# Moving the hidden-state half-swap DMAs from the sync queue to the scalar queue, and deepening the two digit rings by one slot each

A Trainium2 kernel in raw Bass, reviewed for correctness before it was run.

## The reference

~~~python
import numpy as np
import jax
import jax.numpy as jnp
def _softmax(x, axis=-1):
    return jax.nn.softmax(x, axis=axis)
def _gelu(x):
    return jax.nn.gelu(x, approximate=True)
def _silu(x):
    return jax.nn.silu(x)
def _sigmoid(x):
    return jax.nn.sigmoid(x)
def _layernorm(x, axis=-1, eps=1e-05):
    m = jnp.mean(x, axis=axis, keepdims=True)
    v = jnp.var(x, axis=axis, keepdims=True)
    return (x - m) / jnp.sqrt(v + eps)
def _scatter_add(tgt, idx, src, axis=0):
    return tgt.at[idx].add(src)
def _segment_sum(src, seg, n):
    return jax.ops.segment_sum(src, seg, n)
kernel_name = 'mk_rec_standalone_d1_rec_r8_b161b8'
def setup_inputs(seed: int=0):
    np.random.seed(seed)
    _w = jnp.asarray
    def _rec_inputs():
        import jax
        import jax.numpy as jnp
        _rk = jax.random.key(seed)
        r_goby_idx = jax.random.randint(jax.random.fold_in(_rk, 1), (2048,), 0, 100, jnp.int32)
        r_is_indel = jax.random.randint(jax.random.fold_in(_rk, 2), (2048,), 0, 2, jnp.int32)
        r_matches_ref = jax.random.randint(jax.random.fold_in(_rk, 3), (2048,), 0, 2, jnp.int32)
        r_from_seq = jax.random.randint(jax.random.fold_in(_rk, 4), (2048, 64), 0, 85, jnp.int32)
        r_to_seq = jax.random.randint(jax.random.fold_in(_rk, 5), (2048, 64), 0, 85, jnp.int32)
        r_count_fwd = jax.random.randint(jax.random.fold_in(_rk, 6), (2048,), 28, 99994, jnp.int32)
        r_count_rev = jax.random.randint(jax.random.fold_in(_rk, 7), (2048,), 22, 12498, jnp.int32)
        r_nwf_numbers = jax.random.randint(jax.random.fold_in(_rk, 8), (11, 2048, 32), 0, 100, jnp.int32)
        r_nwf_freqs = jax.random.randint(jax.random.fold_in(_rk, 9), (11, 2048, 32), 0, 1000, jnp.int32)
        return (r_goby_idx, r_is_indel, r_matches_ref, r_from_seq, r_to_seq, r_count_fwd, r_count_rev, r_nwf_numbers, r_nwf_freqs)
    r_goby_idx, r_is_indel, r_matches_ref, r_from_seq, r_to_seq, r_count_fwd, r_count_rev, r_nwf_numbers, r_nwf_freqs = _rec_inputs()
    def _L0_rec_setup():
        import jax, jax.numpy as jnp
        import numpy as np
        B = 512
        LS = 64
        LN = 32
        FM = [0, 0, 1, 1, 2, 2, 3, 3, 4, 5, 5]
        def lstm_last(x, Wx, Wh, b):
            Bs, H = (x.shape[0], Wh.shape[0])
            def step(carry, xt):
                h, c = carry
                g = xt @ Wx + h @ Wh + b
                i, f, gg, o = jnp.split(g, 4, axis=-1)
                c = jax.nn.sigmoid(f) * c + jax.nn.sigmoid(i) * jnp.tanh(gg)
                h = jax.nn.sigmoid(o) * jnp.tanh(c)
                return ((h, c), None)
            init = (jnp.zeros((Bs, H), x.dtype), jnp.zeros((Bs, H), x.dtype))
            (h, _), _ = jax.lax.scan(step, init, jnp.swapaxes(x, 0, 1))
            return h
        key = jax.random.key(seed)
        ks = jax.random.split(key, 24)
        s = 0.1
        inp = {}
        inp['goby_idx'] = jax.random.randint(ks[0], (B,), 0, 100)
        inp['is_indel'] = jax.random.randint(ks[1], (B,), 0, 2)
        inp['matches_ref'] = jax.random.randint(ks[2], (B,), 0, 2)
        inp['from_seq'] = jax.random.randint(ks[3], (B, LS), 0, 85)
        inp['to_seq'] = jax.random.randint(ks[4], (B, LS), 0, 85)
        inp['count_fwd'] = jax.random.randint(ks[5], (B,), 0, 12500)
        inp['count_rev'] = jax.random.randint(ks[6], (B,), 0, 12500)
        inp['nwf_numbers'] = jax.random.randint(ks[7], (11, B, LN), 0, 100)
        inp['nwf_freqs'] = jax.random.randint(ks[8], (11, B, LN), 0, 1000)
        inp['goby_emb'] = jax.random.normal(ks[9], (100, 4)) * s
        inp['bool_emb'] = jax.random.normal(ks[10], (2, 2)) * s
        inp['count_emb'] = jax.random.normal(ks[11], (12500, 5)) * s
        inp['base_emb'] = jax.random.normal(ks[12], (85, 6)) * s
        inp['seq_Wx'] = jax.random.normal(ks[13], (6, 256)) * s
        inp['seq_Wh'] = jax.random.normal(ks[14], (64, 256)) * s
        inp['seq_b'] = jnp.zeros((256,))
        inp['nwf_num_emb'] = jax.random.normal(ks[15], (6, 1000, 4)) * s
        inp['nwf_freq_emb'] = jax.random.normal(ks[16], (6, 1000, 4)) * s
        inp['nwf_Wx'] = jax.random.normal(ks[17], (6, 8, 32)) * s
        inp['nwf_Wh'] = jax.random.normal(ks[18], (6, 8, 32)) * s
        inp['nwf_b'] = jnp.zeros((6, 32))
        inp['reduce_W'] = jax.random.normal(ks[19], (234, 64)) * s
        inp['reduce_b'] = jnp.zeros((64,))
        return inp
    _L0_rec_all = _L0_rec_setup()
    _L0_rec_in = {k: v for k, v in _L0_rec_all.items() if k in ('goby_emb', 'bool_emb', 'count_emb', 'base_emb', 'seq_Wx', 'seq_Wh', 'seq_b', 'nwf_num_emb', 'nwf_freq_emb', 'nwf_Wx', 'nwf_Wh', 'nwf_b', 'reduce_W', 'reduce_b')}
    del _L0_rec_all
    return {'r_goby_idx': r_goby_idx, 'r_is_indel': r_is_indel, 'r_matches_ref': r_matches_ref, 'r_from_seq': r_from_seq, 'r_to_seq': r_to_seq, 'r_count_fwd': r_count_fwd, 'r_count_rev': r_count_rev, 'r_nwf_numbers': r_nwf_numbers, 'r_nwf_freqs': r_nwf_freqs, 'L0_rec_goby_emb': _L0_rec_in['goby_emb'], 'L0_rec_bool_emb': _L0_rec_in['bool_emb'], 'L0_rec_count_emb': _L0_rec_in['count_emb'], 'L0_rec_base_emb': _L0_rec_in['base_emb'], 'L0_rec_seq_Wx': _L0_rec_in['seq_Wx'], 'L0_rec_seq_Wh': _L0_rec_in['seq_Wh'], 'L0_rec_seq_b': _L0_rec_in['seq_b'], 'L0_rec_nwf_num_emb': _L0_rec_in['nwf_num_emb'], 'L0_rec_nwf_freq_emb': _L0_rec_in['nwf_freq_emb'], 'L0_rec_nwf_Wx': _L0_rec_in['nwf_Wx'], 'L0_rec_nwf_Wh': _L0_rec_in['nwf_Wh'], 'L0_rec_nwf_b': _L0_rec_in['nwf_b'], 'L0_rec_reduce_W': _L0_rec_in['reduce_W'], 'L0_rec_reduce_b': _L0_rec_in['reduce_b']}
def reference(r_goby_idx, r_is_indel, r_matches_ref, r_from_seq, r_to_seq, r_count_fwd, r_count_rev, r_nwf_numbers, r_nwf_freqs, L0_rec_goby_emb, L0_rec_bool_emb, L0_rec_count_emb, L0_rec_base_emb, L0_rec_seq_Wx, L0_rec_seq_Wh, L0_rec_seq_b, L0_rec_nwf_num_emb, L0_rec_nwf_freq_emb, L0_rec_nwf_Wx, L0_rec_nwf_Wh, L0_rec_nwf_b, L0_rec_reduce_W, L0_rec_reduce_b):
    import jax
    import jax.numpy as jnp
    def _L0_rec_ref(goby_emb, bool_emb, count_emb, base_emb, seq_Wx, seq_Wh, seq_b, nwf_num_emb, nwf_freq_emb, nwf_Wx, nwf_Wh, nwf_b, reduce_W, reduce_b, goby_idx, is_indel, matches_ref, from_seq, to_seq, count_fwd, count_rev, nwf_numbers, nwf_freqs):
        import jax, jax.numpy as jnp
        import numpy as np
        B = 512
        LS = 64
        LN = 32
        FM = [0, 0, 1, 1, 2, 2, 3, 3, 4, 5, 5]
        def lstm_last(x, Wx, Wh, b):
            Bs, H = (x.shape[0], Wh.shape[0])
            def step(carry, xt):
                h, c = carry
                g = xt @ Wx + h @ Wh + b
                i, f, gg, o = jnp.split(g, 4, axis=-1)
                c = jax.nn.sigmoid(f) * c + jax.nn.sigmoid(i) * jnp.tanh(gg)
                h = jax.nn.sigmoid(o) * jnp.tanh(c)
                return ((h, c), None)
            init = (jnp.zeros((Bs, H), x.dtype), jnp.zeros((Bs, H), x.dtype))
            (h, _), _ = jax.lax.scan(step, init, jnp.swapaxes(x, 0, 1))
            return h
        fm = jnp.array(FM)
        m_from = lstm_last(base_emb[from_seq], seq_Wx, seq_Wh, seq_b)
        m_to = lstm_last(base_emb[to_seq], seq_Wx, seq_Wh, seq_b)
        def enc(ne, fe, Wx, Wh, b, nums, fr):
            x = jnp.concatenate([ne[nums], fe[fr]], axis=-1)
            return lstm_last(x, Wx, Wh, b)
        nwf = jax.vmap(enc)(nwf_num_emb[fm], nwf_freq_emb[fm], nwf_Wx[fm], nwf_Wh[fm], nwf_b[fm], nwf_numbers, nwf_freqs)
        nwf = jnp.swapaxes(nwf, 0, 1).reshape(goby_idx.shape[0], 11 * 8)
        feats = jnp.concatenate([goby_emb[goby_idx], bool_emb[is_indel], bool_emb[matches_ref], m_from, m_to, count_emb[count_fwd], count_emb[count_rev], nwf], axis=-1)
        return jax.nn.relu(feats @ reduce_W + reduce_b)
    y = _L0_rec_ref(L0_rec_goby_emb, L0_rec_bool_emb, L0_rec_count_emb, L0_rec_base_emb, L0_rec_seq_Wx, L0_rec_seq_Wh, L0_rec_seq_b, L0_rec_nwf_num_emb, L0_rec_nwf_freq_emb, L0_rec_nwf_Wx, L0_rec_nwf_Wh, L0_rec_nwf_b, L0_rec_reduce_W, L0_rec_reduce_b, r_goby_idx, r_is_indel, r_matches_ref, r_from_seq, r_to_seq, r_count_fwd, r_count_rev, r_nwf_numbers, r_nwf_freqs)
    return y
_drawn_inputs = setup_inputs
def setup_inputs(seed=0):
    import zlib
    import numpy as np
    out = dict(_drawn_inputs(seed))
    spreads = {'L0_rec_seq_b': (0.0, 0.1), 'L0_rec_nwf_b': (0.0, 0.1), 'L0_rec_reduce_b': (0.0, 0.1)}
    factors = {}
    for name, (base, spread) in spreads.items():
        noise = np.random.default_rng([zlib.crc32(name.encode()), seed]).standard_normal(out[name].shape)
        drawn = base * np.exp(spread * noise) if base else spread * noise
        out[name] = jnp.asarray(drawn.astype(out[name].dtype))
    for name, factor in factors.items():
        out[name] = (out[name] * factor).astype(out[name].dtype)
    return out
~~~

## The kernel before

This version passed the check below.

Parts that the change does not touch are left out, as marked.

~~~python
from contextlib import ExitStack
import numpy as np
import concourse.bass as bass
from concourse import mybir
F32 = mybir.dt.float32
BF16 = mybir.dt.bfloat16
I32 = mybir.dt.int32
I16 = mybir.dt.int16
ALU = mybir.AluOpType
ACT = mybir.ActivationFunctionType
P = 128
B = 2048
SLOTS = B // P
LANES = P
SEQ_T, NWF_T = 64, 32
SEQ_H, SEQ_E, VOCAB = 64, 6, 85
NWF_H, NWF_E, NWF_ROWS = 8, 8, 1000
FEATURES = 11
COLS = FEATURES * LANES
SETS = [(0, 2), (2, 2), (4, 2), (6, 2), (8, 1), (9, 2)]
NSETS = len(SETS)
OUT = 64
CH = 512
CELLS = []
for _r in range(NWF_T + 1):
    for _p in range(2):
        if _r < NWF_T:
            CELLS += [("seq", 2 * _r + _p, 0), ("seq", 2 * _r + _p, 1)]
        if _r:
            CELLS.append(("nwf", _r - 1, _p))
NCELLS = len(CELLS)
NUMBER = {x: n for n, x in enumerate(CELLS)}
NWF_AT = [(0, 512), (1024, 192)]
SEGMENTS = [([(0, 0, 256), (1, 256, 256)], [(2, 0, 256), (3, 256, 256)]),
            ([(4, 0, 128), (5, 128, 64)], [(5, 0, 192)])]
GATES = [(2, ACT.Tanh), (0, ACT.Sigmoid), (1, ACT.Sigmoid), (3, ACT.Sigmoid)]
FORGET = 2
PAIRS = []
for _m, (_f, _n) in enumerate(SETS):
    if _n == 2:
        PAIRS += [[(_ty, _m, (0, 1)), (_ty, _m, (2, 3))] for _ty in range(2)]
    else:
        PAIRS.append([(_ty, _m, (0, 1, 2, 3)) for _ty in range(2)])
NPAIRS = len(PAIRS)
ALL_PAIRS = NPAIRS * NWF_T
SET_LAST = [max(j for j, pair in enumerate(PAIRS) if pair[0][1] == m) for m in range(NSETS)]
STORED = [[0, 1, 2, 3, 5, 4], [4, 0, 1, 2, 3, 5]]
def set_at(ty, m):
    return sum(SETS[k][1] for k in STORED[ty][:STORED[ty].index(m)])
def stored_pair(j):
    ty, m, quads = PAIRS[j][0]
    return (FEATURES * ty + set_at(ty, m)) // 2
PAIRS_AT = [[] for _ in CELLS]
SETS_AT = [[] for _ in CELLS]
for _r in range(NWF_T):
    _j = NPAIRS * _r
    _share = [3, 3, 3, 2] if _r == 0 else [2, 2, 2, 2, 2, 1]
    _first = NUMBER["seq", 2 * _r, 0]
    for _k, _n in enumerate(_share):
        PAIRS_AT[_first + _k] = list(range(_j, _j + _n))
        _j += _n
        SETS_AT[_first + _k + 1] += [(_r, m) for m in range(NSETS)
                                     if _j - _n <= NPAIRS * _r + SET_LAST[m] < _j]
AHEAD, X_RING = 2, 3
LOW_RING, HIGH_RING, HOT_RING, KEPT_RING = 3, 4, 2, 4
def later_seq(n):
    kind, step, k = CELLS[n]
    s = 2 * step + k + AHEAD
    return s if kind == "seq" and s < 2 * SEQ_T else None
LAST = NCELLS - 1
LAST_SEQ = NUMBER["seq", SEQ_T - 1, 1]
USES = [("sx", _s) for _s in range(AHEAD)]
for _n in range(NCELLS):
    USES += [("x", _r, _m) for _r, _m in SETS_AT[_n]]
    USES += [("gate", _n, 0), ("gate", _n, 1), ("gate", _n, 3)]
    if later_seq(_n) is not None:
        USES.append(("sx", later_seq(_n)))
    if _n == LAST_SEQ + 1:
        USES.append(("small",))
USE = {x: n for n, x in enumerate(USES)}
LOW_BASE, LOW_BITS = 128.0, 0x4300
HIGH_BASE, HIGH_BITS = 2.0, 0x4000
SMALL_DIMS = 19
REST = FEATURES * NWF_H + SMALL_DIMS
X_ROWS = 9 * SEQ_E
C_ID, C_RED, C_DIAG, C_LOW, C_HIGH, C_SEQ, C_XP, C_BP, C_ALL = 0, 128, 192, 256, 257, 258, 259, 262, 265
def at_least(eng, sem, value):
    if value > 0:
        eng.wait_ge(sem, value)
def build(nc, goby_idx, is_indel, matches_ref, from_seq, to_seq, count_fwd, count_rev, numbers, freqs,
          goby_emb, bool_emb, count_emb, base_emb, seq_Wx, seq_Wh, seq_b, num_emb, freq_emb,
          nwf_Wx, nwf_Wh, nwf_b, reduce_W, reduce_b, consts, out):
    ctx = ExitStack()
    with ctx:
        def sb(name, shape, dt, stack=ctx):
            return stack.enter_context(nc.sbuf_tensor(name, shape, dt))
        def sem(name):
            return ctx.enter_context(nc.semaphore(name))
        low_dram = nc.dram_tensor("low_digits", [NWF_T, 2 * FEATURES, 4, CH], BF16, kind="Internal").ap()
        high_dram = nc.dram_tensor("high_digits", [NWF_T, FEATURES, 4, 2, CH], BF16, kind="Internal").ap()
        tok_dram = nc.dram_tensor("seq_tokens", [SEQ_T, SLOTS // 2, 2, 2, LANES], BF16, kind="Internal").ap()
        h_dram = nc.dram_tensor("last_h", [SLOTS, NWF_H, COLS], F32, kind="Internal").ap()
        cst = sb("cst", [P, C_ALL], F32)
        seq_wh = sb("seq_wh", [P, 4, SEQ_H], F32)
        seq_wx = sb("seq_wx", [P, 4, SEQ_H], BF16)
        seq_out_w = sb("seq_out_w", [P, OUT], F32)
        nwf_w = sb("nwf_w", [P, 2, NSETS, 4, 64], F32)
        nwf_bias = sb("nwf_bias", [P, NSETS * 4, 8, 8], BF16)
        ones = sb("ones", [P, CH], BF16)
        tab = sb("tab", [P, 3, 2 * NSETS, 32], BF16)
        seq_tab = sb("seq_tab", [P, 64], BF16)
        rest_w = sb("rest_w", [REST, OUT], F32)
        small_rows = sb("small_rows", [P, SLOTS, 32], F32)
        few_idx = sb("few_idx", [P, 5, SLOTS], I32)
        nwf_rows = sb("nwf_rows", [P, NSETS * 4, 8], F32)
        bias_f = sb("bias_f", [P, NSETS * 32], F32)
        prep = ExitStack()
        nidx = FEATURES * SLOTS * NWF_T
        nwf_in = [sb(f"nwf_in{k}", [P, nidx], I32, prep) for k in range(2)]
        seq_in = [sb(f"seq_in{k}", [P, SLOTS * SEQ_T], I32, prep) for k in range(2)]
        near = sb("near", [P, nidx], I16, prep)
        wrap = sb("wrap", [P, nidx], I16, prep)
        dig = [sb(f"dig{k}", [P, nidx], BF16, prep) for k in range(2)]
        turned = [sb(f"turned{k}", [P, nidx], BF16, prep) for k in range(2)]
        ident_bf = sb("ident_bf", [P, P], BF16, prep)
        NT = 2 * NSETS + 1
        tab_f = sb("tab_f", [P, NT, 32], F32, prep)
        tab_r = sb("tab_r", [P, NT, 32], F32, prep)
        tab_p = sb("tab_p", [P, 3, NT, 32], BF16, prep)
        XB = 4 * SEQ_H + NSETS * 32
        xb_f = sb("xb_f", [P, XB], F32, prep)
        xb_r = sb("xb_r", [P, XB], F32, prep)
        xb_p = sb("xb_p", [P, 3, XB], BF16, prep)
        xb_s = sb("xb_s", [P, XB], F32, prep)
        xb_t = sb("xb_t", [P, XB], F32, prep)
        few_in = sb("few_in", [P, 5, SLOTS], I32, prep)
        few_f = sb("few_f", [P, 5, SLOTS], F32, prep)
        tp = [prep.enter_context(nc.psum_tensor(f"tp{n}", [P, 4, LANES], BF16)) for n in range(4)]
        s_cst = sem("s_cst")
        s_few = sem("s_few")
        s_in = [sem(f"s_in{k}") for k in range(4)]
        s_zero = sem("s_zero")
        s_weights = sem("s_weights")
        s_rows = sem("s_rows")
        s_tables = sem("s_tables")
        s_late = sem("s_late")
        s_gather = sem("s_gather")
        s_few_idx = sem("s_few_idx")
        s_small_set = sem("s_small_set")
        s_digits = sem("s_digits")
        s_turned = sem("s_turned")
        s_evicted = sem("s_evicted")
        s_stored = [sem(f"s_stored{k}") for k in range(2)]
        s_chain = sem("s_chain")
        PASSES = [(0, "seq"), (1, "seq"), (2, "low"), (2, "high"), (3, "low"), (3, "high")]
        GROUPS = [2] * 2 + [FEATURES] * 4
        STORES = [2] * 2 + [4, 8] * 2
        groups_before = [sum(GROUPS[:n]) for n in range(len(PASSES) + 1)]
        def stores_before(n):
            return sum(STORES[m] for m in range(n) if m % 2 == n % 2)
        def turned_at(n, grp):
            flat = turned[n % 2][:, :]
# ... lines 163 to 167 left out
        def store_pass(sp, n):
            k, kind = PASSES[n]
            half = turned[n % 2]
            sp.wait_ge(s_evicted, groups_before[n + 1])
            if kind == "seq":
                for odd in range(2):
                    sp.dma_start(tok_dram[:, :, k, odd, :], half[64 * odd:64 * odd + 64, 0:8 * LANES]
                                 .rearrange("p (h l) -> p h l", h=8)).then_inc(s_stored[n % 2], 16)
            else:
                for r in range(4):
                    rows = half[32 * r:32 * r + 32, :]
                    if kind == "low":
                        sp.dma_start(low_dram[:, FEATURES * (k - 2):FEATURES * (k - 1), r, :],
# ... lines 181 to 218 left out
        SMALL = [(n, s) for n in range(5) for s in range(SLOTS)]
        EARLY = 36
        LATE = 4
        with nc.Block() as block:
# ... lines 223 to 248 left out
            @block.scalar
            def _(act):
                for n, (k, kind) in enumerate(PASSES):
                    if n >= 2:
                        act.wait_ge(s_stored[n % 2], 16 * stores_before(n))
                    for grp in range(GROUPS[n]):
                        at = groups_before[n] + grp
                        act.wait_ge(s_turned, at + 1)
                        nc.scalar.copy(turned_at(n, grp), tp[at % 4][:, :, :]).then_inc(s_evicted, 1)
            @block.gpsimd
# ... lines 259 to 351 left out
        seq_hot = sb("seq_hot", [P, 2, 4 * CH], BF16, work)
        low = sb("low", [P, LOW_RING, 2, 4 * CH], BF16, work)
        high = sb("high", [P, HIGH_RING, 2, CH], BF16, work)
        hot = sb("hot", [P, HOT_RING, 2, 4 * CH], BF16, work)
        kept = sb("kept", [P, KEPT_RING, 2, CH], F32, work)
        gates = {g: sb(f"gate{g}", [P, 2, 2 * CH], F32, work) for g in (0, 1, 3)}
        ig = sb("ig", [P, 2, 2 * CH], F32, work)
# ... lines 359 to 364 left out
        ab = [work.enter_context(nc.psum_tensor(f"ab{n}", [P, 2, CH], F32)) for n in range(2)]
        f_ps = work.enter_context(nc.psum_tensor("f_ps", [P, 2, CH], F32))
        e_ps = work.enter_context(nc.psum_tensor("e_ps", [P, 2, CH], F32))
# ... lines 368 to 372 left out
        f_done = sem("f_done")
        low_here = [sem(f"low_here{n}") for n in range(LOW_RING)]
        high_here = [sem(f"high_here{n}") for n in range(HIGH_RING)]
        hot_ready = sem("hot_ready")
        looked_up = sem("looked_up")
# ... lines 378 to 381 left out
        tanh_ready = sem("tanh_ready")
        h_ready = sem("h_ready")
        h_swapped = {("seq", 0): sem("h_swapped_s0"), ("seq", 1): sem("h_swapped_s1"),
                     ("nwf", 0): sem("h_swapped_n0"), ("nwf", 1): sem("h_swapped_n1")}
# ... lines 386 to 392 left out
        def width(n):
            kind, _, k = CELLS[n]
            return CH if kind == "seq" else NWF_AT[k][1]
        def h_blocks(n):
            kind, _, k = CELLS[n]
            return seq_h[:, k, :, :] if kind == "seq" else nwf_h[k][:, :, :]
# ... lines 399 to 418 left out
        def seq_lookup(pe, s):
# ... lines 420 to 426 left out
            last.then_inc(ab_ready, 1)
        def seq_store_x(act, s):
            act.wait_ge(ab_ready, USE["sx", s] + 1)
            nc.scalar.copy(seq_x[:, s % X_RING, :, :], ab[USE["sx", s] % 2][:, :, :]).then_inc(ab_done, 1)
        def load_pair(sp, p):
            step, j = divmod(p, NPAIRS)
            k = stored_pair(j)
            at_least(sp, hot_ready, p - LOW_RING + 1)
            sp.dma_start(low[:, p % LOW_RING, :, :],
                         low_dram[step:step + 1, 2 * k:2 * k + 2, :, :].rearrange("t u r c -> t u (r c)")
                         .to_broadcast([P, 2, 4 * CH])).then_inc(low_here[p % LOW_RING], 16)
            at_least(sp, kept_ready, p - HIGH_RING + 1)
            for g in range(4):
                sp.dma_start(high[32 * g:32 * g + 32, p % HIGH_RING, :, :].rearrange("p u c -> p (u c)"),
                             high_dram[step, k, g:g + 1, :, :].rearrange("g u c -> g (u c)")
                             .to_broadcast([32, 2 * CH])).then_inc(high_here[p % HIGH_RING], 16)
        def compare_pair(dve, p):
            at_least(dve, low_here[p % LOW_RING], 16 * (p // LOW_RING + 1))
            at_least(dve, looked_up, p - HOT_RING + 1)
            nc.vector.tensor_scalar(hot[:, p % HOT_RING, :, :].rearrange("p u c -> p (u c)"),
                                    low[:, p % LOW_RING, :, :].rearrange("p u c -> p (u c)"),
                                    cst[:, C_LOW:C_LOW + 1], None, ALU.is_equal).then_inc(hot_ready, 1)
        def look_up(pe, p):
            at_least(pe, hot_ready, p + 1)
            at_least(pe, kept_ready, p)
            for i, (ty, m, _) in enumerate(PAIRS[p % NPAIRS]):
                for part in range(3):
                    for g in range(4):
                        last = nc.tensor.matmul(e_ps[32 * g:32 * g + 32, i, :], tab[:, part, 2 * m + ty, :],
                                                hot[:, p % HOT_RING, i, g * CH:(g + 1) * CH],
                                                start=(part == 0), stop=(part == 2))
            last.then_inc(looked_up, 1)
        def keep_wanted(dve, p):
            at_least(dve, high_here[p % HIGH_RING], 4 * 16 * (p // HIGH_RING + 1))
            at_least(dve, looked_up, p + 1)
            if p >= KEPT_RING:
                r, j = divmod(p - KEPT_RING, NPAIRS)
                dve.wait_ge(ab_ready, USE["x", r, PAIRS[j][0][1]] + 1)
            nc.vector.scalar_tensor_tensor(out=kept[:, p % KEPT_RING, :, :].rearrange("p u c -> p (u c)"),
                                           in0=high[:, p % HIGH_RING, :, :].rearrange("p u c -> p (u c)"),
                                           scalar=cst[:, C_HIGH:C_HIGH + 1],
                                           in1=e_ps[:, :, :].rearrange("p u c -> p (u c)"),
                                           op0=ALU.is_equal, op1=ALU.mult).then_inc(kept_ready, 1)
        def set_input(pe, r, m):
# ... lines 471 to 476 left out
            for ty, k, q, p, i in units:
                last = nc.tensor.matmul(to[32 * q:32 * q + 32, 0, 0:n], cst[:, C_RED + 32 * ty:C_RED + 32 * ty + 32],
                                        kept[:, (NPAIRS * r + p) % KEPT_RING, i, k * n:(k + 1) * n],
                                        start=(ty == 0), stop=(ty == 1))
            last.then_inc(ab_ready, 1)
        def store_x(act, r, m):
            f, count = SETS[m]
            what = ("x", r, m)
            act.wait_ge(ab_ready, USE[what] + 1)
            nc.scalar.copy(nwf_x[:, r % 2, f * LANES:(f + count) * LANES],
                           ab[USE[what] % 2][:, 0, 0:count * LANES]).then_inc(ab_done, 1)
        def gate(pe, n, g):
            kind, step, k = CELLS[n]
            place = GATES[g][0]
            h = h_blocks(n)
            if g == 0:
                if kind == "seq":
                    ab_is_done(pe, ("sx", 2 * step + k))
                else:
                    ab_is_done(pe, ("x", step, 3 if k == 0 else 5))
                if step:
                    at_least(pe, h_ready, NUMBER[kind, step - 1, k] + 1)
                    at_least(pe, h_swapped[kind, k], 32 * step)
            if g == FORGET:
                at_least(pe, c_ready, n)
                bank = f_ps
            else:
                bank = begin_use(pe, ("gate", n, g))
            def tiles(lhs, rhs_p, rhs_q, cols_p, cols_q, start, stop):
                for block, rhs, cols, swap in ((0, rhs_p, cols_p, 0), (1, rhs_q, cols_q, 1)):
                    if rhs is None:
                        continue
                    for half in range(2):
                        rows = slice(64 * half, 64 * half + 64)
                        to = 64 * (half ^ swap)
                        last = nc.tensor.matmul(bank[to:to + 64, block, cols], lhs(half, block), rhs(rows),
                                                start=start, stop=stop)
                return last
            if kind == "seq":
                x = seq_x[:, (2 * step + k) % X_RING, :, :]
                every = slice(0, CH)
                tiles(lambda half, block: seq_wx[64 * half:64 * half + 64, place, :],
                      lambda rows: x[rows, 0, :], lambda rows: x[rows, 1, :], every, every, True, False)
                last = tiles(lambda half, block: seq_wh[64 * half:64 * half + 64, place, :],
                             lambda rows: h[rows, 0, :], lambda rows: h[rows, 2, :], every, every, False, True)
            else:
                at, w = NWF_AT[k]
                x = nwf_x[:, step % 2, :]
                ps, qs = SEGMENTS[k]
                for i in range(max(len(ps), len(qs))):
                    both = [s[i] if i < len(s) else None for s in (ps, qs)]
                    cols = [slice(s[1], s[1] + s[2]) if s else None for s in both]
                    def of(view, block):
                        if both[block] is None:
                            return None
                        return lambda rows: view(rows, block, both[block][1], both[block][2])
                    def bias_rhs(rows, block, a, c):
                        return ones[rows, 0:c]
                    def x_rhs(rows, block, a, c):
                        return x[rows, at + w * block + a:at + w * block + a + c]
                    def h_rhs(rows, block, a, c):
                        return h[rows, 2 * block, a:a + c]
                    tiles(lambda half, block: nwf_bias[64 * half:64 * half + 64, 4 * both[block][0] + place, :, :]
                          .rearrange("p s u -> p (s u)"),
                          of(bias_rhs, 0), of(bias_rhs, 1), cols[0], cols[1], True, False)
                    tiles(lambda half, block: nwf_w[64 * half:64 * half + 64, 1 - half, both[block][0], place, :],
                          of(x_rhs, 0), of(x_rhs, 1), cols[0], cols[1], False, False)
                    last = tiles(lambda half, block: nwf_w[64 * half:64 * half + 64, half, both[block][0], place, :],
                                 of(h_rhs, 0), of(h_rhs, 1), cols[0], cols[1], False, True)
            last.then_inc(f_ready if g == FORGET else ab_ready, 1)
        def activate(act, n, g):
            w = width(n)
            what = ("gate", n, g)
            act.wait_ge(ab_ready, USE[what] + 1)
            at_least(act, h_ready if g == 3 else ig_ready, n - 1)
            nc.scalar.activation(gates[g][:, n % 2, 0:2 * w].rearrange("p (b c) -> p b c", b=2),
                                 ab[USE[what] % 2][:, :, 0:w], GATES[g][1]).then_inc(ab_done, 1)
        def activate_f(act, n):
            w = width(n)
            act.wait_ge(f_ready, n + 1)
            nc.scalar.activation(f_ps[:, :, 0:w], f_ps[:, :, 0:w], GATES[FORGET][1]).then_inc(f_done, 1)
        def input_product(pool, n):
            w = 2 * width(n)
            ab_is_done(pool, ("gate", n, 1))
            at_least(pool, c_ready, n - 1)
            nc.gpsimd.tensor_tensor(ig[:, n % 2, 0:w], gates[0][:, n % 2, 0:w], gates[1][:, n % 2, 0:w],
                                    ALU.mult).then_inc(ig_ready, 1)
        def by_blocks(view, n):
            return view.rearrange("p (b c) -> p b c", b=2)
        def scale_c(dve, n):
            w = width(n)
            if n == 0:
                dve.wait_ge(state_set, 1)
            dve.wait_ge(f_done, n + 1)
            nc.vector.tensor_tensor(f_ps[:, :, 0:w], by_blocks(c_of(n), n), f_ps[:, :, 0:w],
                                    ALU.mult).then_inc(c_scaled, 1)
        def add_c(dve, n):
            w = width(n)
            dve.wait_ge(c_scaled, n + 1)
            dve.wait_ge(ig_ready, n + 1)
            nc.vector.tensor_tensor(by_blocks(c_of(n), n), by_blocks(ig[:, n % 2, 0:2 * w], n), f_ps[:, :, 0:w],
                                    ALU.add).then_inc(c_ready, 1)
        def tanh_of(act, n):
            w = 2 * width(n)
            at_least(act, c_ready, n + 1)
            at_least(act, h_ready, n - 1)
            nc.scalar.activation(tanh_c[:, n % 2, 0:w], c_of(n), ACT.Tanh).then_inc(tanh_ready, 1)
        def new_h(pool, n):
            w = 2 * width(n)
            at_least(pool, tanh_ready, n + 1)
            ab_is_done(pool, ("gate", n, 3))
            nc.gpsimd.tensor_tensor(h_blocks(n)[:, 0:2, :].rearrange("p b c -> p (b c)"),
                                    gates[3][:, n % 2, 0:w], tanh_c[:, n % 2, 0:w], ALU.mult).then_inc(h_ready, 1)
        def swap_h(sp, n):
            kind, _, k = CELLS[n]
            sp.wait_ge(h_ready, n + 1)
            for half in range(2):
                sp.dma_start(h_blocks(n)[64 * half:64 * half + 64, 2, :],
                             h_blocks(n)[64 - 64 * half:128 - 64 * half, 1, :]).then_inc(h_swapped[kind, k], 16)
        def place_nwf_w(dve, z, part):
            src = slice(64 * part, 64 * part + 64)
            row = 64 * (part ^ z)
            nc.vector.tensor_tensor(
                nwf_w[row:row + 64, z, :, :, :].rearrange("p m g (s u) -> p (m g) s u", u=8),
                nwf_rows[src, :, None, :].to_broadcast([64, NSETS * 4, 8, 8]),
                cst[src, None, C_DIAG:C_DIAG + 64].rearrange("p o (s u) -> p o s u", u=8)
                .to_broadcast([64, NSETS * 4, 8, 8]), ALU.mult).then_inc(nwf_w_ready, 1)
        def load_later(sp, p):
            if p < ALL_PAIRS:
                load_pair(sp, p)
        def regroup_h(queue, part):
            kind, step, k = "nwf", NWF_T - 1, part
            at, w = NWF_AT[k]
            queue.wait_ge(h_ready, NUMBER[kind, step, k] + 1)
            queue.wait_ge(h_swapped[kind, k], 32 * NWF_T)
            for block in range(2):
                queue.dma_start(h_dram[:, :, at + w * block:at + w * (block + 1)].rearrange("s u c -> (s u) c"),
                                nwf_h[k][:, 2 * block, :]).then_inc(h_in_dram[k], 16)
            queue.wait_ge(h_in_dram[k], 32)
            for j in range(at // LANES, (at + 2 * w) // LANES):
                queue.dma_start(rest[NWF_H * j:NWF_H * j + NWF_H, :, :],
                                h_dram[:, :, j * LANES:(j + 1) * LANES].rearrange("s u b -> u s b")
                                ).then_inc(rest_here, 16)
        with nc.Block() as block:
            @block.sync
            def _(sp):
                for s in range(2):
                    load_tokens(sp, s)
                for p in range(LOW_RING):
                    load_pair(sp, p)
                for dst, src in late_dmas:
                    sp.dma_start(dst, src).then_inc(s_late, 16)
                for s in range(2, 4):
                    load_tokens(sp, s)
                for n in range(NCELLS):
                    if n >= 2:
                        swap_h(sp, n - 2)
                    for p in PAIRS_AT[n]:
                        load_later(sp, p + LOW_RING)
                    s = later_seq(n)
                    if s is not None and s + 2 < 2 * SEQ_T:
                        load_tokens(sp, s + 2)
                swap_h(sp, LAST - 1)
                swap_h(sp, LAST)
                ab_is_done(sp, ("small",))
                for s in range(4):
                    sp.dma_start(rest[FEATURES * NWF_H:REST, s::4, :],
                                 small[32 * s:32 * s + SMALL_DIMS, :].rearrange("d (q b) -> d q b", q=4)
                                 ).then_inc(rest_here, 16)
                for part in range(2):
                    regroup_h(sp, part)
                for z in range(2):
                    sp.wait_ge(y_ready, z + 1)
                    sp.dma_start(out.rearrange("(b s) o -> b s o", s=SLOTS)[:, 8 * z:8 * z + 8, :],
                                 y[:, 8 * z:8 * z + 8, :]).then_inc(y_stored, 16)
                sp.wait_ge(y_stored, 32)
            @block.vector
            def _(dve):
                nc.vector.tensor_copy(nwf_bias[:, :, :, :],
                                      bias_f[:, :].rearrange("p (c u) -> p c u", u=8)[:, :, None, :]
                                      .to_broadcast([P, NSETS * 4, 8, 8])).then_inc(nwf_w_ready, 1)
                for s in range(AHEAD):
                    seq_compare(dve, s)
                compare_pair(dve, 0)
                for n in range(NCELLS):
                    if n < 4:
                        place_nwf_w(dve, *divmod(n, 2))
                    pairs = PAIRS_AT[n]
                    for p in pairs[:-1]:
                        keep_wanted(dve, p)
                        compare_pair(dve, p + 1)
                    if len(pairs) == 1:
                        keep_wanted(dve, pairs[0])
                    if pairs and pairs[-1] + 1 < ALL_PAIRS:
                        compare_pair(dve, pairs[-1] + 1)
                    if later_seq(n) is not None:
                        seq_compare(dve, later_seq(n))
                    if len(pairs) > 1:
                        keep_wanted(dve, pairs[-1])
                    scale_c(dve, n)
                    add_c(dve, n)
                for z in range(2):
                    dve.wait_ge(y_summed, z + 1)
                    nc.vector.tensor_scalar(y[:, 8 * z:8 * z + 8, :].rearrange("b s o -> b (s o)"), e_ps[:, z, :],
                                            0.0, None, ALU.max).then_inc(y_ready, 1)
            @block.gpsimd
            def _(pool):
                nc.gpsimd.memset(seq_h[:, :, :, :], 0.0)
                nc.gpsimd.memset(seq_c[:, :, :], 0.0)
                for k in range(2):
                    nc.gpsimd.memset(nwf_h[k][:, :, :], 0.0)
                    last = nc.gpsimd.memset(nwf_c[k][:, :], 0.0)
                last.then_inc(state_set, 1)
                for n in range(NCELLS):
                    if later_seq(n) is not None:
                        pool.wait_ge(seq_hot_ready, later_seq(n) + 1)
                    input_product(pool, n)
                    if n:
                        new_h(pool, n - 1)
                    gather_small(pool, SMALL[EARLY + LATE * n:EARLY + LATE * (n + 1)])
                new_h(pool, LAST)
            @block.scalar
            def _(act):
                for s in range(AHEAD):
                    seq_store_x(act, s)
                for n in range(NCELLS):
                    for r, m in SETS_AT[n]:
                        store_x(act, r, m)
                    activate(act, n, 0)
                    if n:
                        tanh_of(act, n - 1)
                    activate(act, n, 1)
                    activate_f(act, n)
                    activate(act, n, 3)
                    if later_seq(n) is not None:
                        seq_store_x(act, later_seq(n))
                    if n == LAST_SEQ + 1:
                        act.wait_ge(ab_ready, USE[("small",)] + 1)
                        act.wait_ge(hot_ready, ALL_PAIRS)
                        nc.scalar.copy(small, ab[USE[("small",)] % 2][:, 0, :]).then_inc(ab_done, 1)
                tanh_of(act, LAST)
            @block.tensor
            def _(pe):
                for s in range(AHEAD):
                    seq_lookup(pe, s)
                pe.wait_ge(state_set, 1)
                for n in range(NCELLS):
                    if n == NUMBER["nwf", 0, 0]:
                        pe.wait_ge(nwf_w_ready, 5)
                    pairs = PAIRS_AT[n]
                    for p in pairs[:1]:
                        look_up(pe, p)
                    for r, m in SETS_AT[n]:
                        set_input(pe, r, m)
                    gate(pe, n, 0)
                    for p in pairs[1:-1]:
                        look_up(pe, p)
                    gate(pe, n, 1)
                    gate(pe, n, FORGET)
                    if len(pairs) > 1:
                        look_up(pe, pairs[-1])
                    gate(pe, n, 3)
                    if later_seq(n) is not None:
                        seq_lookup(pe, later_seq(n))
                    if n == LAST_SEQ + 1:
                        pe.wait_ge(s_gather, 16 * len(SMALL))
                        to = begin_use(pe, ("small",))
                        rows = small_rows[:, :, :].rearrange("b s d -> b (s d)")
                        for q in range(4):
                            last = nc.tensor.transpose(to[:, 0, q * LANES:(q + 1) * LANES], rows[:, q * P:(q + 1) * P],
                                                       cst[:, C_ID:C_ID + P])
                        last.then_inc(ab_ready, 1)
                y_ps = [e_ps[:, z, :].rearrange("b (s o) -> b s o", s=8) for z in range(2)]
                pe.wait_ge(s_late, 16 * len(late_dmas))
                pe.wait_ge(h_ready, LAST_SEQ + 1)
                for k in range(2):
                    pe.wait_ge(h_swapped["seq", k], 32 * SEQ_T)
                for s in range(SLOTS):
                    k, block, at = s // 8, 2 * (s % 8 // 4), s % 4 * LANES
                    nc.tensor.matmul(y_ps[s // 8][:, s % 8, :], seq_h[:, k, block, at:at + LANES], seq_out_w[:, :],
                                     start=(s % 8 == 0), stop=False, skip_group_check=True)
                pe.wait_ge(rest_here, 16 * (4 + FEATURES))
                for s in range(SLOTS):
                    last = nc.tensor.matmul(y_ps[s // 8][:, s % 8, :], rest[:, s, :], rest_w[:, :],
                                            start=False, stop=(s % 8 == 7), skip_group_check=True)
                    if s % 8 == 7:
                        last.then_inc(y_summed, 1)
        work.close()
def constants():
    c = np.zeros((P, C_ALL), np.float32)
    c[:, C_ID:C_ID + P] = np.eye(P, dtype=np.float32)
    p = np.arange(P)
    quarter, high, dim = p // 32, (p % 32) // 4, p % 4
    for ty in range(2):
        c[p, C_RED + 32 * ty + 8 * quarter + 4 * ty + dim] = 1.0
    c[:, C_DIAG:C_DIAG + 64] = (p[:, None] % 64) // 8 == np.arange(64)[None, :] // 8
    c[:, C_LOW] = LOW_BASE + p
    c[:, C_HIGH] = HIGH_BASE * 2.0 ** high
    c[:, C_SEQ] = np.where(p < VOCAB, p, -1)
    row = p % 64
    for j in range(3):
        c[:, C_XP + j] = (row // (3 * SEQ_E) == j) * (row < X_ROWS) + (row == X_ROWS + j)
        c[:, C_BP + j] = row == j
    return c
_INS = ["r_goby_idx", "r_is_indel", "r_matches_ref", "r_from_seq", "r_to_seq", "r_count_fwd", "r_count_rev",
        "r_nwf_numbers", "r_nwf_freqs", "L0_rec_goby_emb", "L0_rec_bool_emb", "L0_rec_count_emb",
        "L0_rec_base_emb", "L0_rec_seq_Wx", "L0_rec_seq_Wh", "L0_rec_seq_b", "L0_rec_nwf_num_emb",
        "L0_rec_nwf_freq_emb", "L0_rec_nwf_Wx", "L0_rec_nwf_Wh", "L0_rec_nwf_b", "L0_rec_reduce_W",
        "L0_rec_reduce_b"]
def kernel(**inputs):
    import concourse.bacc as bacc
    from concourse.bass_utils import run_bass_kernel_spmd
    nc = bacc.Bacc("TRN2", target_bir_lowering=False, num_devices=1)
    arrays, args = {}, []
    for name in _INS:
        a = np.ascontiguousarray(inputs[name])
        arrays[f"in_{name}"] = a
        args.append(nc.dram_tensor(f"in_{name}", a.shape, mybir.dt.from_np(a.dtype), kind="ExternalInput").ap())
    c = constants()
    arrays["in_consts"] = c
    args.append(nc.dram_tensor("in_consts", c.shape, F32, kind="ExternalInput").ap())
    args.append(nc.dram_tensor("out_y", (B, OUT), F32, kind="ExternalOutput").ap())
    build(nc, *args)
    r = run_bass_kernel_spmd(nc, [arrays], core_ids=[0])
    return r.results[0]["out_y"]
~~~

## The change

The change takes the small DMAs that exchange the upper and lower halves of each new hidden state off the sync queue, where they sat among the large digit and token loads, and issues them from the scalar engine. They go just before the third gate's activation, which already waits for the same `h_ready` value, so the wait should cost the scalar engine nothing extra. With the sync queue left to loads, `LOW_RING` and `HIGH_RING` grow from 3 and 4 to 4 and 5 so that digits are fetched further ahead.

~~~diff
--- before.py
+++ after.py
@@ -61,9 +61,9 @@
         _j += _n
         SETS_AT[_first + _k + 1] += [(_r, m) for m in range(NSETS)
                                      if _j - _n <= NPAIRS * _r + SET_LAST[m] < _j]
 AHEAD, X_RING = 2, 3
-LOW_RING, HIGH_RING, HOT_RING, KEPT_RING = 3, 4, 2, 4
+LOW_RING, HIGH_RING, HOT_RING, KEPT_RING = 4, 5, 2, 4
 def later_seq(n):
     kind, step, k = CELLS[n]
     s = 2 * step + k + AHEAD
     return s if kind == "seq" and s < 2 * SEQ_T else None
@@ -586,13 +586,13 @@
             at_least(pool, tanh_ready, n + 1)
             ab_is_done(pool, ("gate", n, 3))
             nc.gpsimd.tensor_tensor(h_blocks(n)[:, 0:2, :].rearrange("p b c -> p (b c)"),
                                     gates[3][:, n % 2, 0:w], tanh_c[:, n % 2, 0:w], ALU.mult).then_inc(h_ready, 1)
-        def swap_h(sp, n):
+        def swap_h(act, n):
             kind, _, k = CELLS[n]
-            sp.wait_ge(h_ready, n + 1)
+            act.wait_ge(h_ready, n + 1)
             for half in range(2):
-                sp.dma_start(h_blocks(n)[64 * half:64 * half + 64, 2, :],
+                act.dma_start(h_blocks(n)[64 * half:64 * half + 64, 2, :],
                              h_blocks(n)[64 - 64 * half:128 - 64 * half, 1, :]).then_inc(h_swapped[kind, k], 16)
         def place_nwf_w(dve, z, part):
             src = slice(64 * part, 64 * part + 64)
             row = 64 * (part ^ z)
@@ -628,17 +628,13 @@
                     sp.dma_start(dst, src).then_inc(s_late, 16)
                 for s in range(2, 4):
                     load_tokens(sp, s)
                 for n in range(NCELLS):
-                    if n >= 2:
-                        swap_h(sp, n - 2)
                     for p in PAIRS_AT[n]:
                         load_later(sp, p + LOW_RING)
                     s = later_seq(n)
                     if s is not None and s + 2 < 2 * SEQ_T:
                         load_tokens(sp, s + 2)
-                swap_h(sp, LAST - 1)
-                swap_h(sp, LAST)
                 ab_is_done(sp, ("small",))
                 for s in range(4):
                     sp.dma_start(rest[FEATURES * NWF_H:REST, s::4, :],
                                  small[32 * s:32 * s + SMALL_DIMS, :].rearrange("d (q b) -> d q b", q=4)
@@ -706,16 +702,20 @@
                     if n:
                         tanh_of(act, n - 1)
                     activate(act, n, 1)
                     activate_f(act, n)
+                    if n >= 2:
+                        swap_h(act, n - 2)
                     activate(act, n, 3)
                     if later_seq(n) is not None:
                         seq_store_x(act, later_seq(n))
                     if n == LAST_SEQ + 1:
                         act.wait_ge(ab_ready, USE[("small",)] + 1)
                         act.wait_ge(hot_ready, ALL_PAIRS)
                         nc.scalar.copy(small, ab[USE[("small",)] % 2][:, 0, :]).then_inc(ab_done, 1)
+                swap_h(act, LAST - 1)
                 tanh_of(act, LAST)
+                swap_h(act, LAST)
             @block.tensor
             def _(pe):
                 for s in range(AHEAD):
                     seq_lookup(pe, s)
~~~

## The check

The check is the build for the chip, then a run in the instruction-level simulator with its race detector on. The run must end, and the outputs must be finite and agree with the reference within bounds. The ways it can end:

A. it passes
B. a data race: two accesses to the same memory (SBUF, PSUM or DRAM) that nothing orders, a PSUM bank conflict among them
C. a semaphore race: a wait that different increments can meet, or an increment or clear that is not ordered with a wait and can change what the wait sees
D. deadlock or hang: instructions wait on each other for ever, whether the build finds the cycle, the simulator stops, or the run times out
E. NaN or inf turns up in an output or on the way
F. wrong values: finite, but they differ from the reference by more than the check allows
G. a read of memory that was never written or still holds another tile's data, or an access out of bounds
H. the build refuses the kernel: no space, an operand or instruction that the hardware rules do not allow, or a check of the builder such as low-precision accumulation
I. the chip stops the program with an error

## The review, before the run

**Where the swap now sits.** On the scalar engine, cell n runs `activate(act, n, 0)`, `tanh_of(act, n - 1)`, `activate(act, n, 1)`, `activate_f(act, n)`, and only then `swap_h(act, n - 2)`. The swap's own wait, `act.wait_ge(h_ready, n + 1)` with n-2 put in, asks for n-1. That is exactly what `activate(act, n, 3)` asks for through `at_least(act, h_ready if g == 3 else ig_ready, n - 1)`, so the swap's inputs are not the problem.

**Who needs the swap.** `gate(pe, n, 0)` waits with `at_least(pe, h_swapped[kind, k], 32 * step)` before its first matmul. The question is how many cells separate one step of a chain from its next.
- For r = 1 to 31 six cells alternate seq, seq, nwf, so a seq chain returns after 3 cells. The swap of n-3 is issued in scalar cell n-1, which is early enough.
- For r = 0 there are no nwf cells: n = 0..3 are (seq,0,0), (seq,0,1), (seq,1,0), (seq,1,1). The distance is 2. It is also 2 for n = 4 and 5, and for ("nwf",31,1) at the end.

**Cell 2, worked.**
- PE reaches `gate(pe, 2, 0)` with step = 1 and k = 0. It needs `h_ready` >= 1 and `h_swapped["seq",0]` >= 32.
- The only increments of that semaphore for step 0 are the two DMAs of `swap_h(act, 0)`, 16 each.
- Scalar issues `swap_h(act, 0)` in its cell 2, after `activate(act, 2, 0)`.
- That activation begins with `act.wait_ge(ab_ready, USE[what] + 1)` for ("gate", 2, 0). The matching increment is on the last matmul of `gate(pe, 2, 0)`.

PE therefore waits for a DMA that scalar has not issued, and scalar waits for a matmul that PE has not issued. Each engine has its own in-order stream here. The Trainium skill ("Trainium Architecture — The Big Picture") describes engines with separate program counters that meet only through semaphores.

Nothing else can break the cycle. `h_ready` does reach 1, because `tanh_of(act, 0)` and `new_h(pool, 0)` both belong to cell 1. The old sync-queue call in cell 2 waited for `h_ready`, behind loads whose waits need nothing from `gate(pe, 2, 0)`, so it was free of this loop.

**Checked and found safe.**
- Low ring: `16 * (p // LOW_RING + 1)` with one semaphore per slot. Reuse is guarded by `hot_ready >= p - LOW_RING + 1`. Sync preloads 4 pairs and then loads p + 4.
- High ring: four DMAs of 16 per fill, against the wait for `4 * 16 * (p // HIGH_RING + 1)`. Reuse is guarded by `kept_ready >= p - 4`. The one-slot difference between the rings is as before.
- The sync stream no longer waits on `h_ready` in the loop. `regroup_h` still waits for `h_ready` and for `h_swapped` to reach `32 * NWF_T`.
- Swap hazards: `new_h` waits through `ab_is_done` for gate 3 before `h_ready` rises, so a swap cannot overwrite block 2 while this step's matmuls read it.
- The tail is sound: `swap_h(act, LAST)` follows `tanh_of(act, LAST)`, which `new_h(pool, LAST)` needs.
- The scalar queue may issue these plain copies, and the semaphore totals per chain stay 32 per step.
- Numerics and layouts are unchanged.

**Space.** The rings add 8 KiB + 2 KiB = 10 KiB per partition. The visible buffers and the sizes inferred for the hidden ones come near the usable limit, about 208 KiB. `small` waits on `hot_ready, ALL_PAIRS`, which suggests that it shares the low ring. This should fit, but the omitted lines leave some doubt.

**Least trusted place:** `swap_h(act, n - 2)` placed after `activate(act, n, 0)`, at n = 2.

A 2%, B 1%, C 1%, D 87%, E 0.5%, F 0.5%, G 0.5%, H 7%, I 0.5%

Forecast: D

## The result

The version deadlocked.

~~~text
DeadlockException: Deadlock detected!
simulate(): machine quiescent with 5 timeline(s) still parked — deadlock:
  core 0 I-12957: parked on SemWait { wait: SyncWait { sync_type: semaphore, id: 144, ant_name: Some("h_swapped_s0"), wait_mode: sem_ge_imm, wait_value: Some(32), wait_reg: None }, receive_overhead_ns: 12 }
  core 0 I-3591: parked on SemWait { wait: SyncWait { sync_type: semaphore, id: 137, ant_name: Some("looked_up"), wait_mode: sem_ge_imm, wait_value: Some(8), wait_reg: None }, receive_overhead_ns: 11 }
  core 0 I-7371: parked on SemWait { wait: SyncWait { sync_type: semaphore, id: 122, ant_name: Some("seq_hot_ready"), wait_mode: sem_ge_imm, wait_value: Some(5), wait_reg: None }, receive_overhead_ns: 8 }
  core 0 I-862: parked on SemWait { wait: SyncWait { sync_type: semaphore, id: 136, ant_name: Some("hot_ready"), wait_mode: sem_ge_imm, wait_value: Some(9), wait_reg: None }, receive_overhead_ns: 0 }
  core 0 I-8779: parked on SemWait { wait: SyncWait { sync_type: semaphore, id: 123, ant_name: Some("ab_ready"), wait_mode: sem_ge_imm, wait_value: Some(14), wait_reg: None }, receive_overhead_ns: 4 }
  Core 0: PE waits for ACT, ACT waits for PE.
  Core 0: PE is stuck at I-12957 (EventSemaphore, just before kernel.py:512): h_swapped_s0 (Sem144) is 0 and must be >= 32. ACT I-8789 (DMACopy, kernel.py:594) would add 16, but comes 6 instructions after I-8779, where ACT is stuck; 127 more instructions would add to it.
  Core 0: ACT is stuck at I-8779 (EventSemaphore, just before kernel.py:552): ab_ready (Sem123) is 13 and must be >= 14. PE I-12965 (Matmult, kernel.py:512) would add 1, but comes 8 instructions after I-12957, where PE is stuck; 883 more instructions would add to it.
  Core 0: SP is stuck at I-862 (DMACopy, kernel.py:435): hot_ready (Sem136) is 8 and must be >= 9. DVE I-3595 (TensorScalarPtr, kernel.py:446) would add 1, but comes 3 instructions after I-3591, where DVE is stuck; 343 more instructions would add to it.
  Core 0: DVE is stuck at I-3591 (EventSemaphore, just before kernel.py:465): looked_up (Sem137) is 7 and must be >= 8. PE I-12991 (Matmult, kernel.py:455) would add 1, but comes 33 instructions after I-12957, where PE is stuck; 344 more instructions would add to it.
  Core 0: PL is stuck at I-7371 (EventSemaphore, just before kernel.py:562): seq_hot_ready (Sem122) is 4 and must be >= 5. DVE I-3601 (TensorScalarPtr, kernel.py:417) would add 1, but comes 7 instructions after I-3591, where DVE is stuck; 123 more instructions would add to it.
~~~

## The repair

A later version passed the same check. Against the failing version:

~~~diff
--- before.py
+++ after.py
@@ -690,26 +690,28 @@
                     if n:
                         new_h(pool, n - 1)
                     gather_small(pool, SMALL[EARLY + LATE * n:EARLY + LATE * (n + 1)])
                 new_h(pool, LAST)
             @block.scalar
             def _(act):
                 for s in range(AHEAD):
                     seq_store_x(act, s)
                 for n in range(NCELLS):
+                    if 2 <= n < 6 or n == LAST:
+                        swap_h(act, n - 2)
                     for r, m in SETS_AT[n]:
                         store_x(act, r, m)
                     activate(act, n, 0)
                     if n:
                         tanh_of(act, n - 1)
                     activate(act, n, 1)
                     activate_f(act, n)
-                    if n >= 2:
+                    if 6 <= n < LAST:
                         swap_h(act, n - 2)
                     activate(act, n, 3)
                     if later_seq(n) is not None:
                         seq_store_x(act, later_seq(n))
                     if n == LAST_SEQ + 1:
                         act.wait_ge(ab_ready, USE[("small",)] + 1)
                         act.wait_ge(hot_ready, ALL_PAIRS)
                         nc.scalar.copy(small, ab[USE[("small",)] % 2][:, 0, :]).then_inc(ab_done, 1)
                 swap_h(act, LAST - 1)
~~~

## Which parts matter

Each of these was run through the same check:

- only the part of the repair at lines 699 to 699 (from `for r, m in SETS_AT[n]:`) of the failing version: failed with a data race ("RaceCondition: Single-core race (core 0) / READ(seq_h) without proper synchronization with prior op WRITE(seq_h) that updates h_swapped_s0 to 48, but this READ only waited on h_swapped_s0 >= 32. The prior op is SDMA packets on HWDGE queue of Activation (qActDynamicHW) engines 0,1,2,3,4,5,6,7,8,9,10,11,12,13,14,15 (#2 on engine 0). / Prior Instruction I-8792 : ACT DMACopy wait:S[h_ready]>=1 out=[dt.float32@seq_h_set+1024:[[3072, 64], [1, 512]]] in=[dt.float32@seq_h_set+197120:[[3072, 64], [1, 512]]] queue=qActDynamicHW mode=Copy oob_is_err=True cce_op=Alu")
- only the part of the repair at lines 706 to 706 (from `if n >= 2:`) of the failing version: deadlocked, as before

## Why

**The fault.** In the scalar loop, `swap_h(act, n - 2)` was placed after `activate(act, n, 0)`. For cell 2 this puts the producer of a value behind a wait that needs that value.

**Code order.**
- PE, cell 2: `look_up` of pair 6, `set_input` for sets (0,1) and (0,2), then `gate(pe, 2, 0)`. Before its first matmul that gate waits with `at_least(pe, h_swapped[kind, k], 32 * step)`, here `h_swapped_s0` >= 32. Eight matmuls follow, and the last one increments `ab_ready`.
- ACT, cell 2: two `store_x` calls, then `activate(act, 2, 0)`, which starts with `act.wait_ge(ab_ready, USE[what] + 1)`. After it come `tanh_of`, `activate(act, 2, 1)`, `activate_f`, and then `swap_h(act, 0)`, which supplies the 32.

PE waits for DMAs that stand behind ACT's wait. ACT waits for a matmul that stands behind PE's wait.

**The numbers agree.** The uses of `ab` run as follows:
- 0 and 1 are the two initial `sx` entries.
- 2 to 4 are the gates of cell 0, and 5 is its `sx`.
- 6 is x(0,0), 7 to 9 are the gates of cell 1, and 10 is its `sx`.
- 11 and 12 are x(0,1) and x(0,2).
- 13 is gate 0 of cell 2.

ACT therefore needs `ab_ready` 14, and the tool reports "is 13 and must be >= 14". `h_swapped_s0` is 0 because no swap has been issued.

The other three waits follow from these two. DVE wants `looked_up` 8, which is pair 7, looked up after gate 0. SP wants `hot_ready` 9 so that it can load pair 12. Pool wants `seq_hot_ready` 5.

On the old sync queue the swap waited for `h_ready` behind loads, not behind a gate's activation, and that version passed, so this loop did not exist.

**Why these cells.** A late swap of cell n-2 helps only a consumer in cell n+1 or later. Cells 0 to 3 are consumed in cells 2 to 5, two cells on. So is ("nwf", 30, 1), cell 189, which is consumed in cell 191, `LAST`. Other seq cells that have a next step return after three cells. The other nwf cells that have one return after at least four.

**The repair.** The added `if 2 <= n < 6 or n == LAST:` issues exactly those five swaps at the head of the scalar cell, before any wait on that cell's gates. Such a swap waits for `h_ready` n-1, which comes from the engines' work in cell n-1 and before, not from the gates of cell n. This removes the cycle and does not hide it.

`if 6 <= n < LAST:` replaces `if n >= 2:` so that those swaps are not issued twice. The runs show that both lines are needed:
- With only the early calls, the first swap is issued twice. The repeat raises `h_swapped_s0` to 48 and writes block 2 of `seq_h` again, while a reader "only waited on h_swapped_s0 >= 32". That race comes from the duplicate; the failing version's code issues each swap once.
- With only the narrowed condition, the swaps of cells 0 to 3 and 189 are never issued, and the kernel deadlocks again.

The ring depths 4 and 5 stay in the passing version, so they have nothing to do with the fault. Renaming `sp` to `act` inside `swap_h` stays too.

**Not settled.** The run stopped at cell 2, so the stalls at cells 3 to 5 and at `LAST` are read from the code. Issuing every swap at the head of its cell was not run. Whether the move to the scalar queue gains time is not shown.

## On a chip

The same cycle would hang a chip, since each engine's stream would stop at a semaphore wait that only the other can satisfy. The Trainium skill ("Debugging Trainium Hangs") lists unsatisfiable semaphore waits as a cause of kernel hangs; no chip run is shown.

## The review in hindsight

The forecast was right, and so was the place: `swap_h(act, n - 2)` after `activate(act, n, 0)`, at n = 2. The step that decided it was counting how many cells lie between one step of a chain and its next. It used the real `CELLS` order and did not stop at the steady state of three. That gave a distance of 2 for cells 2 to 5 and for ("nwf", 31, 1), which are exactly the cells the repair treats separately.

It also saw that the swap's own wait on `h_ready` was harmless, because `activate(act, n, 3)` needs the same value. The danger was the earlier `ab_ready` wait on the same engine. Its remaining doubt about SBUF space is closed by the repaired version, which keeps the deeper rings and passes.

## What to carry to other kernels

When an instruction moves to another engine's queue, list every wait that now stands before it, not only its own. Check whether any of those waits needs something that its consumer produces. Count the producer-to-consumer distance in the first and last trips separately, because prologue and epilogue cells can be closer together than the steady state. When a call moves for some trips only, narrow the old condition as well: here the duplicate raced, and the narrowed condition alone deadlocked.
